# A change to a kernel

A Trainium2 kernel in raw Bass. Each change is traced through the code before it is run; then its result is given, and at the end why.

## The inputs

The reference program's inputs, by name, type and shape:

~~~text
x: float32 [64, 64, 256]
cond_512: float32 [64, 128]
L0_cond_down_project: float32 [256, 64]
L0_cond_down_gamma: float32 [128, 64]
L0_cond_down_beta: float32 [128, 64]
L0_cond_up_project: float32 [64, 256]
L0_cond_up_gamma: float32 [128, 256]
L0_cond_up_beta: float32 [128, 256]
L1_cond_weight: float32 [256, 256]
L1_cond_bias: float32 [256]
L1_cond_affine_w: float32 [256, 128]
L1_cond_affine_b: float32 [256]
~~~

## The kernel

This version passes the check below.

~~~python
from collections import namedtuple
from contextlib import ExitStack
import concourse.bass as bass
from concourse import mybir
ALU = mybir.AluOpType
ACT = mybir.ActivationFunctionType
F32 = mybir.dt.float32
F32R = mybir.dt.float32r
P = 128
Tile = namedtuple("Tile", "n parity half")
CLAMP = 256.0
EPS = 1e-8
def bass_cond_resid(nc, x, cond, down_project, down_gamma, down_beta, up_project, up_gamma, up_beta,
                    weight, bias, affine_w, affine_b, out):
    B, S, D = x.shape
    H = down_project.shape[1]
    C = cond.shape[1]
    DC = D // P
    T = 512
    TB = T // S
    TILES = B * S // T
    TJ = T // P
    HT = T // 2
    HB = TB // 2
    GAIN = float(C) ** -0.5
    WARM = 8
    assert H == P // 2 and C == P and DC == 2 and TILES >= 8 and TILES % 2 == 0
    x_tiles = x.rearrange("b s d -> (b s) d").rearrange("(t j p) d -> t p j d", p=P, j=TJ)
    out_tiles = out.rearrange("b s d -> (b s) d").rearrange("(t j p) d -> t p j d", p=P, j=TJ)
    with ExitStack() as ctx:
        def sb(name, shape, dt=F32):
            return ctx.enter_context(nc.sbuf_tensor(name, shape, dt))
        def psum(name, shape):
            return ctx.enter_context(nc.psum_tensor(name, shape, F32))
        def sem(name):
            return ctx.enter_context(nc.semaphore(name))
        ident = sb("ident", [P, P])
        ones = sb("ones", [P, H])
        ones_r = sb("ones_r", [P, P], F32R)
        cond_sb = sb("cond_sb", [B, C])
        condT = sb("condT", [C, B])
        dp_sb = sb("dp_sb", [P, DC, H])
        dgb_sb = sb("dgb_sb", [C, 2, H])
        up_sb = sb("up_sb", [P, D])
        up_hi = sb("up_hi", [P, D], F32R)
        up_lo = sb("up_lo", [P, D], F32R)
        ugb_sb = sb("ugb_sb", [C, 2, D])
        w_sb = sb("w_sb", [P, DC, D])
        wT = sb("wT", [P, DC, D])
        wT_sq = sb("wT_sq", [P, DC, D])
        aff_sb = sb("aff_sb", [P, DC, C])
        affT = sb("affT", [C, D])
        vec_rows = sb("vec_rows", [2 * DC, P])
        vec_cols = sb("vec_cols", [P, 2 * DC])
        down_tab = sb("down_tab", [P, 2, TILES, HB])
        up_tab = sb("up_tab", [P, 2, DC, B])
        style = sb("style", [P, DC, B])
        style_sq = sb("style_sq", [P, DC, B])
        demod = sb("demod", [P, DC, B])
        dm_q = sb("dm_q", [P, DC, B])
        dm_r = sb("dm_r", [P, DC, B])
        dm_t = sb("dm_t", [P, DC, B])
        x_nat = sb("x_nat", [P, 2, TJ, D])
        xT = sb("xT", [P, 2, DC, T])
        sum_sc = sb("sum_sc", [P, HT])
        act_hl = sb("act_hl", [P, 2, T], F32R)
        act_sum = sb("act_sum", [P, T])
        off_sc = sb("off_sc", [P, DC, T])
        x2 = sb("x2", [P, TILES, DC, T])
        xm = sb("xm", [P, 2, DC, T])
        z = sb("z", [P, 2, DC, T])
        out_nat = sb("out_nat", [P, TILES, TJ, D])
        ps_io = psum("ps_io", [P, 2 * T])
        ps_down = psum("ps_down", [P, 2, HT])
        pre = ps_down[:, 0]
        ps_sum = psum("ps_sum", [P, T])
        ps_up = psum("ps_up", [P, DC, T])
        ps_y = psum("ps_y", [P, DC, T])
        x_loaded = [sem(f"x_loaded{i}") for i in range(2)]
        out_stored = sem("out_stored")
        cond_in, dp_in, dgb_in, up_in = sem("cond_in"), sem("dp_in"), sem("dgb_in"), sem("up_in")
        ugb_in, w_in, aff_in, vec_in = sem("ugb_in"), sem("w_in"), sem("aff_in"), sem("vec_in")
        zeroed, ident_ready, ones_ready = sem("zeroed"), sem("ident_ready"), sem("ones_ready")
        condT_ps, condT_sb = sem("condT_ps"), sem("condT_sb")
        dtab_ps, dtab_sb = sem("dtab_ps"), sem("dtab_sb")
        utab_ps, utab_sb = sem("utab_ps"), sem("utab_sb")
        affT_ps, affT_sb = sem("affT_ps"), sem("affT_sb")
        wT_ps, wT_sb, wsq_ready = sem("wT_ps"), sem("wT_sb"), sem("wsq_ready")
        style_ps, style_sb, ssq_ready = sem("style_ps"), sem("style_sb"), sem("ssq_ready")
        norm_ps, norm_ready, root_done, newton = sem("norm_ps"), sem("norm_ready"), sem("root_done"), sem("newton")
        up_hi_ready, up_lo_ready = sem("up_hi_ready"), sem("up_lo_ready")
        xT_ps, xT_sb, x_doubled = sem("xT_ps"), sem("xT_sb"), sem("x_doubled")
        down_ps, down_scaled, pre_ready = sem("down_ps"), sem("down_scaled"), sem("pre_ready")
        hi_ready, lo_ready = sem("hi_ready"), sem("lo_ready")
        up_ps, up_scaled, up_added, act_sum_ready = sem("up_ps"), sem("up_scaled"), sem("up_added"), sem("act_sum_ready")
        off_scaled, x2_ready, xm_ready = sem("off_scaled"), sem("x2_ready"), sem("xm_ready")
        end_off_scaled, end_x2_ready, end_xm_ready = sem("end_off_scaled"), sem("end_x2_ready"), sem("end_xm_ready")
        y_ps = [sem(f"y_ps{c}") for c in range(DC)]
        y_scaled = [sem(f"y_scaled{c}") for c in range(DC)]
        y_capped = [sem(f"y_capped{c}") for c in range(DC)]
        z_ready = [sem(f"z_ready{c}") for c in range(DC)]
        z_ps, out_ready = sem("z_ps"), sem("out_ready")
        FIRST = 3
        PAIRS = (TILES - 1 - FIRST) // 2
        def steps(eng, step):
            def peeled(k):
                def tile(lag):
                    n = k - lag
                    return Tile(n, n % 2, n // 2) if 0 <= n < TILES else None
                step(tile, k)
            for k in range(FIRST):
                peeled(k)
            with eng.Fori(0, PAIRS) as pair:
                for u in range(2):
                    def tile(lag):
                        k = FIRST + u - lag
                        return Tile(2 * pair + k, k % 2, pair + k // 2)
                    step(tile, None)
            for k in range(FIRST + 2 * PAIRS, TILES + 3):
                peeled(k)
        def wait(eng, s, count):
            if not isinstance(count, int) or count > 0:
                eng.wait_ge(s, count)
        def at_end(t):
            return isinstance(t.n, int) and t.n == TILES - 1
        def per_batch(table):
            return table.unsqueeze(3).to_broadcast([P, table.shape[1], table.shape[2], S])
        def by_batch(tile):
            return tile.rearrange("p c (b s) -> p c b s", s=S)
        block = ctx.enter_context(nc.Block())
        @block.sync
        def _(sp):
            def load(n, parity):
                wait(sp, xT_ps, n - 1)
                sp.dma_start(x_nat[:, parity], x_tiles[n]).then_inc(x_loaded[parity], 16)
            load(0, 0)
            sp.dma_start(cond_sb[:], cond).then_inc(cond_in, 16)
            sp.dma_start(dp_sb[:], down_project.rearrange("(c p) h -> p c h", p=P)).then_inc(dp_in, 16)
            sp.dma_start(dgb_sb[:, 0], down_gamma).then_inc(dgb_in, 16)
            sp.dma_start(dgb_sb[:, 1], down_beta).then_inc(dgb_in, 16)
            load(1, 1)
            with sp.Fori(1, TILES // 2) as pair:
                for parity in range(2):
                    load(2 * pair + parity, parity)
            with sp.Fori(0, TILES) as n:
                sp.wait_ge(out_ready, n + 2)
                sp.dma_start(out_tiles[n], out_nat[:, n]).then_inc(out_stored, 16)
            sp.wait_ge(out_stored, 16 * TILES)
        @block.scalar
        def _(act):
            act.wait_ge(condT_ps, 1)
            act.activation(condT[:], ps_sum[:, 0:B], ACT.Copy).then_inc(condT_sb, 1)
            act.sem_inc(out_ready, 1)
            def evacuate_xT(t):
                act.wait_ge(xT_ps, t.n + 1)
                wait(act, down_ps, t.n - 1)
                act.activation(xT[:, t.parity].rearrange("p c t -> p (c t)"), ps_io[:], ACT.Copy).then_inc(xT_sb, 1)
            def double(t):
                act.activation(x2[:, t.n].rearrange("p c t -> p (c t)"), ps_io[:], ACT.Copy,
                               scale=2.0).then_inc(x_doubled, 1)
            def relu_high(t):
                act.wait_ge(pre_ready, t.n + 1)
                wait(act, up_ps, t.n - 1)
                act.activation(act_hl[0:H, t.parity, 0:HT], pre[0:H], ACT.Relu)
                act.activation(act_hl[H:P, t.parity, HT:T], pre[H:P], ACT.Relu).then_inc(hi_ready, 1)
            def evacuate_sum(t):
                act.wait_ge(up_ps, t.n + 1)
                wait(act, off_scaled, t.n)
                act.activation(act_sum[:], ps_sum[:], ACT.Copy).then_inc(act_sum_ready, 1)
            def evacuate_out(t):
                act.wait_ge(z_ps, t.n + 1)
                act.activation(out_nat[:, t.n].rearrange("p j d -> p (j d)"), ps_io[:], ACT.Copy).then_inc(out_ready, 1)
            def styles():
                act.wait_ge(affT_sb, 1)
                act.wait_ge(style_ps, 1)
                for c in range(DC):
                    last = act.activation(style[:, c], ps_sum[:, c * B:(c + 1) * B], ACT.Identity,
                                          bias=vec_cols[:, c:c + 1], scale=GAIN)
                last.then_inc(style_sb, 1)
            def evacuate_weight():
                act.wait_ge(wT_ps, 1)
                act.activation(wT[:].rearrange("p c o -> p (c o)"), ps_y[:, 0], ACT.Copy).then_inc(wT_sb, 1)
            def root():
                act.wait_ge(norm_ready, 1)
                act.activation(dm_t[:], dm_q[:], ACT.Sqrt).then_inc(root_done, 1)
            def demodulate(t, c):
                act.wait_ge(y_ps[c], t.n + 1)
                for b in range(TB):
                    tokens = ps_y[:, c, b * S:(b + 1) * S]
                    last = act.activation(tokens, tokens, ACT.Identity, bias=vec_cols[:, DC + c:DC + c + 1],
                                          scale=demod[:, c, bass.ds(t.n * TB + b, 1)])
                last.then_inc(y_scaled[c], 1)
            def step(tile, first):
                if first in (1, 2):
                    evacuate_sum(tile(1))
                if tile(-1):
                    evacuate_xT(tile(-1))
                if tile(1) and first not in (1, 2):
                    evacuate_sum(tile(1))
                if tile(0):
                    relu_high(tile(0))
                if first == 0:
                    styles()
                    evacuate_weight()
                if first == 1:
                    root()
                if tile(-1):
                    double(tile(-1))
                if first == 2:
                    act.wait_ge(newton, 5)
                if tile(2):
                    demodulate(tile(2), 0)
                if tile(3):
                    evacuate_out(tile(3))
            evacuate_xT(Tile(0, 0, 0))
            act.wait_ge(affT_ps, 1)
            act.activation(affT[:], ps_up[:, 1, 0:D], ACT.Copy)
            act.activation(vec_cols[:], ps_up[:, 1, D:D + 2 * DC], ACT.Copy).then_inc(affT_sb, 1)
            double(Tile(0, 0, 0))
            act.wait_ge(up_in, 32)
            act.activation(up_hi[:], up_sb[:], ACT.Copy).then_inc(up_hi_ready, 1)
            steps(act, step)
        @block.vector
        def _(dve):
            dve.memset(ones[:], 1.0)
            dve.memset(ones_r[:].bitcast(F32), 1.0).then_inc(ones_ready, 1)
            dve.wait_ge(dtab_ps, 1)
            for g in range(2):
                for half in range(2):
                    rows = slice(half * H, (half + 1) * H)
                    src = ps_y[rows, 1, g * B:(g + 1) * B].rearrange("p (t b) -> p t b", b=TB)
                    last = dve.tensor_copy(down_tab[rows, g], src[:, :, half * HB:(half + 1) * HB])
            last.then_inc(dtab_sb, 1)
            def tables():
                dve.wait_ge(utab_ps, 1)
                dve.tensor_copy(up_tab[:].rearrange("p g c b -> p (g c b)"), ps_up[:, 0, 0:2 * DC * B]).then_inc(utab_sb, 1)
                dve.wait_ge(utab_sb, 1)
            def add_eps():
                dve.wait_ge(norm_ps, 1)
                dve.tensor_scalar(dm_q[:].rearrange("p c b -> p (c b)"), ps_y[:, 1, 0:DC * B], EPS, None,
                                  ALU.add).then_inc(norm_ready, 1)
            def demodulation():
                dve.wait_ge(root_done, 1)
                dve.reciprocal(dm_r[:], dm_t[:]).then_inc(newton, 1)
                dve.wait_ge(newton, 1)
                dve.tensor_tensor(dm_t[:], dm_r[:], dm_r[:], ALU.mult).then_inc(newton, 1)
                dve.wait_ge(newton, 2)
                dve.tensor_tensor(dm_q[:], dm_t[:], dm_q[:], ALU.mult).then_inc(newton, 1)
                dve.wait_ge(newton, 3)
                dve.tensor_scalar(dm_t[:], dm_q[:], -0.5, 1.5, ALU.mult, ALU.add).then_inc(newton, 1)
                dve.wait_ge(newton, 4)
                dve.tensor_tensor(demod[:], dm_t[:], dm_r[:], ALU.mult).then_inc(newton, 1)
                dve.wait_ge(newton, 5)
            def scale_down(t):
                dve.wait_ge(down_ps, t.n + 1)
                wait(dve, pre_ready, t.n)
                for g, scaled in ((1, sum_sc[:]), (0, pre)):
                    tab = down_tab[:, g, t.n, :].unsqueeze(2).to_broadcast([P, HB, S])
                    last = dve.tensor_tensor(scaled.rearrange("p (b s) -> p b s", s=S),
                                             ps_down[:, g].rearrange("p (b s) -> p b s", s=S), tab, ALU.mult)
                last.then_inc(down_scaled, 1)
            def sum_down(t):
                dve.wait_ge(down_scaled, t.n + 1)
                dve.tensor_tensor(pre, pre, sum_sc[:], ALU.add).then_inc(pre_ready, 1)
            def relu_low(t):
                dve.wait_ge(hi_ready, t.n + 1)
                dve.scalar_tensor_tensor(out=act_hl[H:P, t.parity, 0:HT], in0=pre[0:H], scalar=0.0,
                                         in1=act_hl[0:H, t.parity, 0:HT].bitcast(F32), op0=ALU.max, op1=ALU.subtract)
                dve.scalar_tensor_tensor(out=act_hl[0:H, t.parity, HT:T], in0=pre[H:P], scalar=0.0,
                                         in1=act_hl[H:P, t.parity, HT:T].bitcast(F32), op0=ALU.max,
                                         op1=ALU.subtract).then_inc(lo_ready, 1)
            def scale_up(t):
                dve.wait_ge(up_ps, t.n + 1)
                dve.tensor_tensor(by_batch(ps_up[:]), by_batch(ps_up[:]), per_batch(up_tab[:, 0, :, bass.ds(t.n * TB, TB)]),
                                  ALU.mult).then_inc(up_scaled, 1)
            def add_up(t):
                dve.wait_ge(up_scaled, t.n + 1)
                dve.wait_ge(x_doubled, t.n + 1)
                dve.tensor_tensor(x2[:, t.n], ps_up[:], x2[:, t.n], ALU.add).then_inc(up_added, 1)
            def offset_share(t):
                dve.wait_ge(act_sum_ready, t.n + 1)
                dve.tensor_tensor(ps_sum[:].rearrange("p (b s) -> p b s", s=S),
                                  ps_sum[:].rearrange("p (b s) -> p b s", s=S),
                                  up_tab[:, 1, 1, t.n * TB:(t.n + 1) * TB].unsqueeze(2).to_broadcast([P, TB, S]),
                                  ALU.mult).then_inc(end_off_scaled, 1)
            def modulate_share(t):
                dve.wait_ge(end_off_scaled, 1)
                dve.wait_ge(up_added, t.n + 1)
                dve.tensor_tensor(x2[:, t.n, 1], ps_sum[:], x2[:, t.n, 1], ALU.add).then_inc(end_x2_ready, 1)
                dve.wait_ge(end_x2_ready, 1)
                wait(dve, y_ps[DC - 1], t.n - 1)
                dve.tensor_tensor(xm[:, t.parity, 1].rearrange("p (b s) -> p b s", s=S),
                                  x2[:, t.n, 1].rearrange("p (b s) -> p b s", s=S),
                                  style[:, 1, t.n * TB:(t.n + 1) * TB].unsqueeze(2).to_broadcast([P, TB, S]),
                                  ALU.mult).then_inc(end_xm_ready, 1)
            def demodulate(t, c):
                dve.wait_ge(y_ps[c], t.n + 1)
                tab = demod[:, c, bass.ds(t.n * TB, TB)].unsqueeze(2).to_broadcast([P, TB, S])
                tokens = ps_y[:, c].rearrange("p (b s) -> p b s", s=S)
                dve.tensor_tensor(tokens, tokens, tab, ALU.mult).then_inc(y_scaled[c], 1)
            def cap(t, c):
                dve.wait_ge(y_scaled[c], t.n + 1)
                shift = vec_cols[:, DC + c:DC + c + 1] if c == 1 else 0.0
                dve.tensor_scalar(ps_y[:, c], ps_y[:, c], shift, CLAMP, ALU.add, ALU.min).then_inc(y_capped[c], 1)
            def finish(t, c):
                dve.wait_ge(y_capped[c], t.n + 1)
                dve.scalar_tensor_tensor(out=z[:, t.parity, c], in0=ps_y[:, c], scalar=-CLAMP, in1=x2[:, t.n, c],
                                         op0=ALU.max, op1=ALU.add).then_inc(z_ready[c], 1)
            def step(tile, first):
                if first == 0:
                    dve.wait_ge(dtab_sb, 1)
                if first in (1, 2):
                    scale_up(tile(1))
                    add_up(tile(1))
                if tile(0):
                    scale_down(tile(0))
                if tile(3):
                    cap(tile(3), 1)
                if tile(0):
                    sum_down(tile(0))
                if tile(3):
                    finish(tile(3), 1)
                if first == 0:
                    tables()
                if first == 1:
                    add_eps()
                if first in (0, 1):
                    relu_low(tile(0))
                if tile(1) and first not in (1, 2):
                    scale_up(tile(1))
                    if at_end(tile(1)):
                        offset_share(tile(1))
                    add_up(tile(1))
                    if at_end(tile(1)):
                        modulate_share(tile(1))
                if first == 1:
                    demodulation()
                if tile(0) and first not in (0, 1):
                    relu_low(tile(0))
                if tile(2):
                    demodulate(tile(2), 1)
                    cap(tile(2), 0)
                    finish(tile(2), 0)
            steps(dve, step)
        @block.gpsimd
        def _(pool):
            pool.memset(ident[:], 0.0).then_inc(zeroed, 1)
            pool.wait_ge(zeroed, 1)
            pool.affine_select(out=ident[:], in_=ident[:], compare_op=ALU.not_equal, fill=1.0, base=0,
                               pattern=[[-1, P]], channel_multiplier=1).then_inc(ident_ready, 1)
            pool.dma_start(aff_sb[:], affine_w.rearrange("(c p) w -> p c w", p=P)).then_inc(aff_in, 16)
            pool.dma_start(vec_rows[0:DC], affine_b.rearrange("(c p) -> c p", p=P)).then_inc(vec_in, 16)
            pool.dma_start(vec_rows[DC:2 * DC], bias.rearrange("(c p) -> c p", p=P)).then_inc(vec_in, 16)
            pool.dma_start(up_sb[0:H, :], up_project).then_inc(up_in, 16)
            pool.dma_start(up_sb[H:P, :], up_project).then_inc(up_in, 16)
            pool.dma_start(ugb_sb[:, 0], up_gamma).then_inc(ugb_in, 16)
            pool.dma_start(ugb_sb[:, 1], up_beta).then_inc(ugb_in, 16)
            pool.dma_start(w_sb[:], weight.rearrange("(o p) c -> p o c", p=P)).then_inc(w_in, 16)
            def share(t):
                return 1 if at_end(t) else DC
            def weights():
                pool.wait_ge(up_hi_ready, 1)
                pool.tensor_tensor(up_lo[:], up_sb[:], up_hi[:].bitcast(F32), ALU.subtract).then_inc(up_lo_ready, 1)
                pool.wait_ge(style_sb, 1)
                pool.tensor_tensor(style_sq[:], style[:], style[:], ALU.mult).then_inc(ssq_ready, 1)
                pool.wait_ge(wT_sb, 1)
                pool.tensor_tensor(wT_sq[:], wT[:], wT[:], ALU.mult).then_inc(wsq_ready, 1)
                pool.wait_ge(utab_sb, 1)
            def offset(t):
                pool.wait_ge(act_sum_ready, t.n + 1)
                wait(pool, x2_ready, t.n)
                chunks = share(t)
                sums = by_batch(act_sum[:].unsqueeze(1).to_broadcast([P, chunks, T]))
                pool.tensor_tensor(by_batch(off_sc[:, 0:chunks]), sums,
                                   per_batch(up_tab[:, 1, 0:chunks, bass.ds(t.n * TB, TB)]),
                                   ALU.mult).then_inc(off_scaled, 1)
                pool.wait_ge(off_scaled, t.n + 1)
                pool.wait_ge(up_added, t.n + 1)
                pool.tensor_tensor(x2[:, t.n, 0:chunks], x2[:, t.n, 0:chunks], off_sc[:, 0:chunks],
                                   ALU.add).then_inc(x2_ready, 1)
            def modulate(t):
                pool.wait_ge(x2_ready, t.n + 1)
                wait(pool, y_ps[DC - 1], t.n - 1)
                chunks = share(t)
                pool.tensor_tensor(by_batch(xm[:, t.parity, 0:chunks]), by_batch(x2[:, t.n, 0:chunks]),
                                   per_batch(style[:, 0:chunks, bass.ds(t.n * TB, TB)]), ALU.mult).then_inc(xm_ready, 1)
            def step(tile, first):
                if first == 0:
                    weights()
                if tile(1):
                    offset(tile(1))
                    modulate(tile(1))
            steps(pool, step)
        @block.tensor
        def _(pe):
            def transpose_in(t):
                pe.wait_ge(x_loaded[t.parity], 16 * (t.half + 1))
                wait(pe, x_doubled, t.n)
                wait(pe, out_ready, t.n - 3)
                for c in range(DC):
                    for j in range(TJ):
                        last = pe.transpose(ps_io[:, c * T + j * P:c * T + (j + 1) * P],
                                            x_nat[:, t.parity, j, c * P:(c + 1) * P], ident[:])
                last.then_inc(xT_ps, 1)
            def down(t):
                pe.wait_ge(xT_sb, t.n + 1)
                wait(pe, hi_ready, t.n)
                wait(pe, lo_ready, t.n)
                for g in range(2):
                    for c in range(DC):
                        for half in range(2):
                            last = pe.matmul(ps_down[half * H:(half + 1) * H, g],
                                             dp_sb[:, c] if g == 0 else ones[:],
                                             xT[:, t.parity, c, half * HT:(half + 1) * HT],
                                             start=(c == 0), stop=(c == DC - 1))
                last.then_inc(down_ps, 1)
            def up(t):
                pe.wait_ge(hi_ready, t.n + 1)
                pe.wait_ge(lo_ready, t.n + 1)
                wait(pe, up_added, t.n)
                wait(pe, act_sum_ready, t.n)
                for c in range(DC):
                    pe.matmul(ps_up[:, c], up_hi[:, c * P:(c + 1) * P], act_hl[:, t.parity], start=True, stop=False)
                    pe.matmul(ps_up[:, c], up_lo[:, c * P:(c + 1) * P], act_hl[:, t.parity], start=False, stop=True)
                pe.matmul(ps_sum[:], ones_r[:], act_hl[:, t.parity], start=True, stop=True).then_inc(up_ps, 1)
            def linear(t, o):
                pe.wait_ge(xm_ready, t.n + 1)
                if at_end(t):
                    pe.wait_ge(end_xm_ready, 1)
                wait(pe, z_ready[o], t.n)
                for c in range(DC):
                    last = pe.matmul(ps_y[:, o], wT[:, c, o * P:(o + 1) * P], xm[:, t.parity, c],
                                     start=(c == 0), stop=(c == DC - 1))
                last.then_inc(y_ps[o], 1)
            def transpose_out(t):
                pe.wait_ge(x_doubled, min(t.n + 5, TILES) if isinstance(t.n, int) else t.n + 5)
                pe.wait_ge(out_ready, t.n + 1)
                for c in range(DC):
                    pe.wait_ge(z_ready[c], t.n + 1)
                    for j in range(TJ):
                        last = pe.transpose(ps_io[:, j * D + c * P:j * D + (c + 1) * P],
                                            z[:, t.parity, c, j * P:(j + 1) * P], ident[:])
                last.then_inc(z_ps, 1)
            def keep_busy(count):
                for _ in range(count):
                    pe.matmul(ps_y[:, 0, 0:P], ident[:], ident[:], start=True, stop=True)
            pe.wait_ge(ident_ready, 1)
            keep_busy(WARM)
            pe.wait_ge(cond_in, 16)
            pe.transpose(ps_sum[:, 0:B], cond_sb[:], ident[0:B, 0:B]).then_inc(condT_ps, 1)
            transpose_in(Tile(0, 0, 0))
            pe.wait_ge(condT_sb, 1)
            pe.wait_ge(dgb_in, 32)
            for g in range(2):
                for half in range(2):
                    last = pe.matmul(ps_y[half * H:(half + 1) * H, 1, g * B:(g + 1) * B], dgb_sb[:, g], condT[:],
                                     start=True, stop=True)
            last.then_inc(dtab_ps, 1)
            pe.wait_ge(aff_in, 16)
            pe.wait_ge(vec_in, 32)
            for c in range(DC):
                pe.transpose(ps_up[:, 1, c * P:(c + 1) * P], aff_sb[:, c], ident[:])
            pe.transpose(ps_up[:, 1, D:D + 2 * DC], vec_rows[:], ident[0:2 * DC, 0:2 * DC]).then_inc(affT_ps, 1)
            def tables():
                pe.wait_ge(ugb_in, 32)
                for g in range(2):
                    for c in range(DC):
                        last = pe.matmul(ps_up[:, 0, (g * DC + c) * B:(g * DC + c + 1) * B],
                                         ugb_sb[:, g, c * P:(c + 1) * P], condT[:], start=True, stop=True)
                last.then_inc(utab_ps, 1)
                pe.wait_ge(affT_sb, 1)
                for c in range(DC):
                    last = pe.matmul(ps_sum[:, c * B:(c + 1) * B], affT[:, c * P:(c + 1) * P], condT[:],
                                     start=True, stop=True)
                last.then_inc(style_ps, 1)
            def transpose_weight():
                pe.wait_ge(w_in, 16)
                for c in range(DC):
                    for o in range(DC):
                        last = pe.transpose(ps_y[:, 0, c * D + o * P:c * D + (o + 1) * P],
                                            w_sb[:, o, c * P:(c + 1) * P], ident[:])
                last.then_inc(wT_ps, 1)
            def norms():
                pe.wait_ge(wsq_ready, 1)
                pe.wait_ge(ssq_ready, 1)
                pe.wait_ge(dtab_sb, 1)
                for o in range(DC):
                    for c in range(DC):
                        last = pe.matmul(ps_y[:, 1, o * B:(o + 1) * B], wT_sq[:, c, o * P:(o + 1) * P],
                                         style_sq[:, c], start=(c == 0), stop=(c == DC - 1))
                last.then_inc(norm_ps, 1)
            def step(tile, first):
                if first == 0:
                    pe.wait_ge(dp_in, 16)
                    pe.wait_ge(ones_ready, 1)
                if first == 1:
                    pe.wait_ge(up_lo_ready, 1)
                    pe.wait_ge(utab_sb, 1)
                    pe.wait_ge(style_sb, 1)
                if first in (1, 2):
                    up(tile(1))
                if tile(0):
                    down(tile(0))
                if tile(-1):
                    transpose_in(tile(-1))
                if first == 0:
                    tables()
                    transpose_weight()
                if first == 1:
                    norms()
                    keep_busy(6)
                if tile(1) and first not in (1, 2):
                    up(tile(1))
                if first == 2:
                    pe.wait_ge(wT_sb, 1)
                    pe.wait_ge(norm_ready, 1)
                if tile(2):
                    for o in range(DC):
                        linear(tile(2), o)
                if tile(3):
                    transpose_out(tile(3))
            steps(pe, step)
_INS = ['x', 'cond_512', 'L0_cond_down_project', 'L0_cond_down_gamma', 'L0_cond_down_beta', 'L0_cond_up_project',
        'L0_cond_up_gamma', 'L0_cond_up_beta', 'L1_cond_weight', 'L1_cond_bias', 'L1_cond_affine_w',
        'L1_cond_affine_b']
_OUTS = [((64, 64, 256), 'float32')]
def kernel(**inputs):
    import numpy as _np
    import concourse.bacc as _bacc
    from concourse import mybir as _mybir
    from concourse.bass_utils import run_bass_kernel_spmd as _run
    nc = _bacc.Bacc("TRN2", target_bir_lowering=False, num_devices=1)
    arrays, args = {}, []
    for name in _INS:
        a = _np.ascontiguousarray(inputs[name])
        arrays[f"in_{name}_dram"] = a
        args.append(nc.dram_tensor(f"in_{name}_dram", a.shape, _mybir.dt.from_np(a.dtype), kind="ExternalInput").ap())
    for i, (shape, dtype) in enumerate(_OUTS):
        dt = _mybir.dt.from_np(_np.dtype(dtype))
        args.append(nc.dram_tensor(f"out_{i}_dram", shape, dt, kind="ExternalOutput").ap())
    bass_cond_resid(nc, *args)
    r = _run(nc, [arrays], core_ids=[0])
    return r.results[0]["out_0_dram"]
~~~

## The check

Each version is built for the chip and then run in the instruction-level simulator with its race detector on. The run must end, and the outputs must be finite and agree with the reference within bounds. A version can fail by a data race, a semaphore race, a deadlock, NaN or inf, wrong values, a read of memory that it has not written, or a refusal by the build. The simulator fills memory that was never written with NaN and refuses most reads of bytes that still belong to an earlier tile. The race detector takes semaphore waits and drains, with what follows from them, as order. Queue order serves between TensorE's matmuls and transposes, except in the row-tile case below; on another engine it does not order a compute instruction's write after an earlier compute instruction's read, whatever the distance. It also counts as data races, when nothing orders them, two engines on one PSUM bank and 32-partition quadrant, reads included; two matmuls from different row tiles of one tiling mode into one bank and quadrant; and two Pool instructions in which different Q7 cores both read or both write the same 16 partitions, the cores being counted from each operand's start partition. A wait on an engine's compute instruction covers its earlier compute instructions. Most reads of SBUF or PSUM bytes last written under another tensor's name are refused, padding included.

## Change 1, to the kernel above

~~~diff
--- before.py
+++ after.py
@@ -102,31 +102,36 @@
         z_ps, out_ready = sem("z_ps"), sem("out_ready")
         FIRST = 3
         PAIRS = (TILES - 1 - FIRST) // 2
-        def steps(eng, step):
-            def peeled(k):
-                def tile(lag):
-                    n = k - lag
-                    return Tile(n, n % 2, n // 2) if 0 <= n < TILES else None
-                step(tile, k)
-            for k in range(FIRST):
-                peeled(k)
+        LAST = TILES - 1
+        assert FIRST + 2 * PAIRS == LAST
+        def at(n):
+            return Tile(n, n % 2, n // 2)
+        def steady(eng, step):
             with eng.Fori(0, PAIRS) as pair:
                 for u in range(2):
                     def tile(lag):
                         k = FIRST + u - lag
                         return Tile(2 * pair + k, k % 2, pair + k // 2)
-                    step(tile, None)
-            for k in range(FIRST + 2 * PAIRS, TILES + 3):
-                peeled(k)
+                    step(tile)
         def wait(eng, s, count):
             if not isinstance(count, int) or count > 0:
                 eng.wait_ge(s, count)
-        def at_end(t):
-            return isinstance(t.n, int) and t.n == TILES - 1
+        def shared(t):
+            return isinstance(t.n, int) and t.n >= TILES - 2
+        def shares(t):
+            return t.n - (TILES - 3)
         def per_batch(table):
             return table.unsqueeze(3).to_broadcast([P, table.shape[1], table.shape[2], S])
         def by_batch(tile):
             return tile.rearrange("p c (b s) -> p c b s", s=S)
+        def chunk_by_batch(chunk):
+            return chunk.rearrange("p (b s) -> p b s", s=S)
+        def chunk_per_batch(table):
+            return table.unsqueeze(2).to_broadcast([P, table.shape[1], S])
+        def y_bank(t, c):
+            if isinstance(t.n, int) and t.n == LAST:
+                return ps_down[:].rearrange("p g t -> p (g t)") if c == 0 else ps_sum[:]
+            return ps_y[:, c]
         block = ctx.enter_context(nc.Block())
         @block.sync
         def _(sp):
@@ -142,10 +147,14 @@
             with sp.Fori(1, TILES // 2) as pair:
                 for parity in range(2):
                     load(2 * pair + parity, parity)
-            with sp.Fori(0, TILES) as n:
+            with sp.Fori(0, LAST) as n:
                 sp.wait_ge(out_ready, n + 2)
                 sp.dma_start(out_tiles[n], out_nat[:, n]).then_inc(out_stored, 16)
-            sp.wait_ge(out_stored, 16 * TILES)
+            for part in range(2):
+                sp.wait_ge(out_ready, TILES + 1 + part)
+                blocks = slice(part * TJ // 2, (part + 1) * TJ // 2)
+                sp.dma_start(out_tiles[LAST][:, blocks], out_nat[:, LAST, blocks]).then_inc(out_stored, 16)
+            sp.wait_ge(out_stored, 16 * (TILES + 1))
         @block.scalar
         def _(act):
             act.wait_ge(condT_ps, 1)
@@ -170,6 +179,10 @@
             def evacuate_out(t):
                 act.wait_ge(z_ps, t.n + 1)
                 act.activation(out_nat[:, t.n].rearrange("p j d -> p (j d)"), ps_io[:], ACT.Copy).then_inc(out_ready, 1)
+            def evacuate_last(part):
+                act.wait_ge(z_ps, TILES + part)
+                act.activation(out_nat[:, LAST, part * TJ // 2:(part + 1) * TJ // 2].rearrange("p j d -> p (j d)"),
+                               ps_io[:, part * T:(part + 1) * T], ACT.Copy).then_inc(out_ready, 1)
             def styles():
                 act.wait_ge(affT_sb, 1)
                 act.wait_ge(style_ps, 1)
@@ -190,36 +203,48 @@
                     last = act.activation(tokens, tokens, ACT.Identity, bias=vec_cols[:, DC + c:DC + c + 1],
                                           scale=demod[:, c, bass.ds(t.n * TB + b, 1)])
                 last.then_inc(y_scaled[c], 1)
-            def step(tile, first):
-                if first in (1, 2):
-                    evacuate_sum(tile(1))
-                if tile(-1):
-                    evacuate_xT(tile(-1))
-                if tile(1) and first not in (1, 2):
-                    evacuate_sum(tile(1))
-                if tile(0):
-                    relu_high(tile(0))
-                if first == 0:
-                    styles()
-                    evacuate_weight()
-                if first == 1:
-                    root()
-                if tile(-1):
-                    double(tile(-1))
-                if first == 2:
-                    act.wait_ge(newton, 5)
-                if tile(2):
-                    demodulate(tile(2), 0)
-                if tile(3):
-                    evacuate_out(tile(3))
-            evacuate_xT(Tile(0, 0, 0))
+            evacuate_xT(at(0))
             act.wait_ge(affT_ps, 1)
             act.activation(affT[:], ps_up[:, 1, 0:D], ACT.Copy)
             act.activation(vec_cols[:], ps_up[:, 1, D:D + 2 * DC], ACT.Copy).then_inc(affT_sb, 1)
-            double(Tile(0, 0, 0))
+            double(at(0))
             act.wait_ge(up_in, 32)
             act.activation(up_hi[:], up_sb[:], ACT.Copy).then_inc(up_hi_ready, 1)
-            steps(act, step)
+            evacuate_xT(at(1))
+            relu_high(at(0))
+            styles()
+            evacuate_weight()
+            double(at(1))
+            evacuate_sum(at(0))
+            evacuate_xT(at(2))
+            relu_high(at(1))
+            root()
+            double(at(2))
+            evacuate_sum(at(1))
+            evacuate_xT(at(3))
+            relu_high(at(2))
+            double(at(3))
+            act.wait_ge(newton, 5)
+            demodulate(at(0), 0)
+            def step(tile):
+                evacuate_xT(tile(-1))
+                evacuate_sum(tile(1))
+                relu_high(tile(0))
+                double(tile(-1))
+                demodulate(tile(2), 0)
+                evacuate_out(tile(3))
+            steady(act, step)
+            evacuate_sum(at(LAST - 1))
+            relu_high(at(LAST))
+            demodulate(at(LAST - 2), 0)
+            evacuate_sum(at(LAST))
+            evacuate_out(at(LAST - 3))
+            demodulate(at(LAST - 1), 0)
+            demodulate(at(LAST - 1), 1)
+            evacuate_out(at(LAST - 2))
+            evacuate_out(at(LAST - 1))
+            for part in range(2):
+                evacuate_last(part)
         @block.vector
         def _(dve):
             dve.memset(ones[:], 1.0)
@@ -279,69 +304,112 @@
                 dve.tensor_tensor(x2[:, t.n], ps_up[:], x2[:, t.n], ALU.add).then_inc(up_added, 1)
             def offset_share(t):
                 dve.wait_ge(act_sum_ready, t.n + 1)
-                dve.tensor_tensor(ps_sum[:].rearrange("p (b s) -> p b s", s=S),
-                                  ps_sum[:].rearrange("p (b s) -> p b s", s=S),
-                                  up_tab[:, 1, 1, t.n * TB:(t.n + 1) * TB].unsqueeze(2).to_broadcast([P, TB, S]),
+                dve.tensor_tensor(chunk_by_batch(ps_sum[:]), chunk_by_batch(ps_sum[:]),
+                                  chunk_per_batch(up_tab[:, 1, 1, t.n * TB:(t.n + 1) * TB]),
                                   ALU.mult).then_inc(end_off_scaled, 1)
-            def modulate_share(t):
-                dve.wait_ge(end_off_scaled, 1)
+            def add_share(t):
+                dve.wait_ge(end_off_scaled, shares(t))
                 dve.wait_ge(up_added, t.n + 1)
                 dve.tensor_tensor(x2[:, t.n, 1], ps_sum[:], x2[:, t.n, 1], ALU.add).then_inc(end_x2_ready, 1)
-                dve.wait_ge(end_x2_ready, 1)
+            def modulate_share(t):
+                dve.wait_ge(end_x2_ready, shares(t))
                 wait(dve, y_ps[DC - 1], t.n - 1)
-                dve.tensor_tensor(xm[:, t.parity, 1].rearrange("p (b s) -> p b s", s=S),
-                                  x2[:, t.n, 1].rearrange("p (b s) -> p b s", s=S),
-                                  style[:, 1, t.n * TB:(t.n + 1) * TB].unsqueeze(2).to_broadcast([P, TB, S]),
+                dve.tensor_tensor(chunk_by_batch(xm[:, t.parity, 1]), chunk_by_batch(x2[:, t.n, 1]),
+                                  chunk_per_batch(style[:, 1, t.n * TB:(t.n + 1) * TB]),
                                   ALU.mult).then_inc(end_xm_ready, 1)
             def demodulate(t, c):
                 dve.wait_ge(y_ps[c], t.n + 1)
-                tab = demod[:, c, bass.ds(t.n * TB, TB)].unsqueeze(2).to_broadcast([P, TB, S])
-                tokens = ps_y[:, c].rearrange("p (b s) -> p b s", s=S)
-                dve.tensor_tensor(tokens, tokens, tab, ALU.mult).then_inc(y_scaled[c], 1)
-            def cap(t, c):
+                tokens = chunk_by_batch(y_bank(t, c))
+                dve.tensor_tensor(tokens, tokens, chunk_per_batch(demod[:, c, bass.ds(t.n * TB, TB)]),
+                                  ALU.mult).then_inc(y_scaled[c], 1)
+            def cap(t, c, biased):
                 dve.wait_ge(y_scaled[c], t.n + 1)
-                shift = vec_cols[:, DC + c:DC + c + 1] if c == 1 else 0.0
-                dve.tensor_scalar(ps_y[:, c], ps_y[:, c], shift, CLAMP, ALU.add, ALU.min).then_inc(y_capped[c], 1)
+                dve.tensor_scalar(y_bank(t, c), y_bank(t, c), 0.0 if biased else vec_cols[:, DC + c:DC + c + 1], CLAMP,
+                                  ALU.add, ALU.min).then_inc(y_capped[c], 1)
             def finish(t, c):
                 dve.wait_ge(y_capped[c], t.n + 1)
-                dve.scalar_tensor_tensor(out=z[:, t.parity, c], in0=ps_y[:, c], scalar=-CLAMP, in1=x2[:, t.n, c],
+                dve.scalar_tensor_tensor(out=z[:, t.parity, c], in0=y_bank(t, c), scalar=-CLAMP, in1=x2[:, t.n, c],
                                          op0=ALU.max, op1=ALU.add).then_inc(z_ready[c], 1)
-            def step(tile, first):
-                if first == 0:
-                    dve.wait_ge(dtab_sb, 1)
-                if first in (1, 2):
-                    scale_up(tile(1))
-                    add_up(tile(1))
-                if tile(0):
-                    scale_down(tile(0))
-                if tile(3):
-                    cap(tile(3), 1)
-                if tile(0):
-                    sum_down(tile(0))
-                if tile(3):
-                    finish(tile(3), 1)
-                if first == 0:
-                    tables()
-                if first == 1:
-                    add_eps()
-                if first in (0, 1):
-                    relu_low(tile(0))
-                if tile(1) and first not in (1, 2):
-                    scale_up(tile(1))
-                    if at_end(tile(1)):
-                        offset_share(tile(1))
-                    add_up(tile(1))
-                    if at_end(tile(1)):
-                        modulate_share(tile(1))
-                if first == 1:
-                    demodulation()
-                if tile(0) and first not in (0, 1):
-                    relu_low(tile(0))
-                if tile(2):
-                    demodulate(tile(2), 1)
-                    cap(tile(2), 0)
-                    finish(tile(2), 0)
-            steps(dve, step)
+            def last_chunk():
+                c = DC - 1
+                dve.wait_ge(y_ps[c], TILES)
+                halves = [slice(part * HT, (part + 1) * HT) for part in range(2)]
+                for part in range(2):
+                    tokens = chunk_by_batch(y_bank(at(LAST), c)[:, halves[part]])
+                    first = LAST * TB + part * HB
+                    dve.tensor_tensor(tokens, tokens, chunk_per_batch(demod[:, c, first:first + HB]),
+                                      ALU.mult).then_inc(y_scaled[c], 1)
+                for part in range(2):
+                    tokens = y_bank(at(LAST), c)[:, halves[part]]
+                    dve.wait_ge(y_scaled[c], TILES + part)
+                    dve.tensor_scalar(tokens, tokens, vec_cols[:, DC + c:DC + c + 1], CLAMP, ALU.add,
+                                      ALU.min).then_inc(y_capped[c], 1)
+                for part in range(2):
+                    dve.wait_ge(y_capped[c], TILES + part)
+                    dve.scalar_tensor_tensor(out=z[:, LAST % 2, c, halves[part]],
+                                             in0=y_bank(at(LAST), c)[:, halves[part]], scalar=-CLAMP,
+                                             in1=x2[:, LAST, c, halves[part]], op0=ALU.max,
+                                             op1=ALU.add).then_inc(z_ready[c], 1)
+            dve.wait_ge(dtab_sb, 1)
+            scale_down(at(0))
+            sum_down(at(0))
+            tables()
+            relu_low(at(0))
+            scale_up(at(0))
+            add_up(at(0))
+            scale_down(at(1))
+            sum_down(at(1))
+            add_eps()
+            relu_low(at(1))
+            demodulation()
+            scale_up(at(1))
+            add_up(at(1))
+            scale_down(at(2))
+            sum_down(at(2))
+            relu_low(at(2))
+            demodulate(at(0), 1)
+            cap(at(0), 0, biased=True)
+            cap(at(0), 1, biased=False)
+            finish(at(0), 0)
+            def step(tile):
+                scale_down(tile(0))
+                finish(tile(3), 1)
+                sum_down(tile(0))
+                scale_up(tile(1))
+                add_up(tile(1))
+                relu_low(tile(0))
+                demodulate(tile(2), 1)
+                cap(tile(2), 0, biased=True)
+                cap(tile(2), 1, biased=False)
+                finish(tile(2), 0)
+            steady(dve, step)
+            scale_down(at(LAST))
+            finish(at(LAST - 3), 1)
+            sum_down(at(LAST))
+            scale_up(at(LAST - 1))
+            offset_share(at(LAST - 1))
+            add_up(at(LAST - 1))
+            relu_low(at(LAST))
+            add_share(at(LAST - 1))
+            cap(at(LAST - 2), 0, biased=True)
+            modulate_share(at(LAST - 1))
+            finish(at(LAST - 2), 0)
+            demodulate(at(LAST - 2), 1)
+            cap(at(LAST - 2), 1, biased=False)
+            finish(at(LAST - 2), 1)
+            scale_up(at(LAST))
+            offset_share(at(LAST))
+            add_up(at(LAST))
+            add_share(at(LAST))
+            modulate_share(at(LAST))
+            cap(at(LAST - 1), 0, biased=True)
+            cap(at(LAST - 1), 1, biased=True)
+            finish(at(LAST - 1), 0)
+            finish(at(LAST - 1), 1)
+            demodulate(at(LAST), 0)
+            cap(at(LAST), 0, biased=False)
+            finish(at(LAST), 0)
+            last_chunk()
         @block.gpsimd
         def _(pool):
             pool.memset(ident[:], 0.0).then_inc(zeroed, 1)
@@ -357,7 +425,7 @@
             pool.dma_start(ugb_sb[:, 1], up_beta).then_inc(ugb_in, 16)
             pool.dma_start(w_sb[:], weight.rearrange("(o p) c -> p o c", p=P)).then_inc(w_in, 16)
             def share(t):
-                return 1 if at_end(t) else DC
+                return 1 if shared(t) else DC
             def weights():
                 pool.wait_ge(up_hi_ready, 1)
                 pool.tensor_tensor(up_lo[:], up_sb[:], up_hi[:].bitcast(F32), ALU.subtract).then_inc(up_lo_ready, 1)
@@ -384,13 +452,17 @@
                 chunks = share(t)
                 pool.tensor_tensor(by_batch(xm[:, t.parity, 0:chunks]), by_batch(x2[:, t.n, 0:chunks]),
                                    per_batch(style[:, 0:chunks, bass.ds(t.n * TB, TB)]), ALU.mult).then_inc(xm_ready, 1)
-            def step(tile, first):
-                if first == 0:
-                    weights()
-                if tile(1):
-                    offset(tile(1))
-                    modulate(tile(1))
-            steps(pool, step)
+            weights()
+            for n in range(FIRST - 1):
+                offset(at(n))
+                modulate(at(n))
+            def step(tile):
+                offset(tile(1))
+                modulate(tile(1))
+            steady(pool, step)
+            for n in range(LAST - 1, TILES):
+                offset(at(n))
+                modulate(at(n))
         @block.tensor
         def _(pe):
             def transpose_in(t):
@@ -424,13 +496,17 @@
                     pe.matmul(ps_up[:, c], up_lo[:, c * P:(c + 1) * P], act_hl[:, t.parity], start=False, stop=True)
                 pe.matmul(ps_sum[:], ones_r[:], act_hl[:, t.parity], start=True, stop=True).then_inc(up_ps, 1)
             def linear(t, o):
-                pe.wait_ge(xm_ready, t.n + 1)
-                if at_end(t):
-                    pe.wait_ge(end_xm_ready, 1)
-                wait(pe, z_ready[o], t.n)
-                for c in range(DC):
-                    last = pe.matmul(ps_y[:, o], wT[:, c, o * P:(o + 1) * P], xm[:, t.parity, c],
-                                     start=(c == 0), stop=(c == DC - 1))
+                if not isinstance(t.n, int) or t.n < LAST:
+                    wait(pe, z_ready[o], t.n)
+                elif o == 1:
+                    pe.wait_ge(end_x2_ready, shares(t))
+                for i, c in enumerate(reversed(range(DC)) if shared(t) else range(DC)):
+                    if c == 0:
+                        pe.wait_ge(xm_ready, t.n + 1)
+                    elif shared(t):
+                        pe.wait_ge(end_xm_ready, shares(t))
+                    last = pe.matmul(y_bank(t, o), wT[:, c, o * P:(o + 1) * P], xm[:, t.parity, c],
+                                     start=(i == 0), stop=(i == DC - 1))
                 last.then_inc(y_ps[o], 1)
             def transpose_out(t):
                 pe.wait_ge(x_doubled, min(t.n + 5, TILES) if isinstance(t.n, int) else t.n + 5)
@@ -441,14 +517,24 @@
                         last = pe.transpose(ps_io[:, j * D + c * P:j * D + (c + 1) * P],
                                             z[:, t.parity, c, j * P:(j + 1) * P], ident[:])
                 last.then_inc(z_ps, 1)
-            def keep_busy(count):
+            def transpose_last():
+                pe.wait_ge(out_ready, LAST + 1)
+                pe.wait_ge(z_ready[0], TILES)
+                for part in range(2):
+                    pe.wait_ge(z_ready[1], TILES + part)
+                    for c in range(DC):
+                        for j in range(part * TJ // 2, (part + 1) * TJ // 2):
+                            last = pe.transpose(ps_io[:, j * D + c * P:j * D + (c + 1) * P],
+                                                z[:, LAST % 2, c, j * P:(j + 1) * P], ident[:])
+                    last.then_inc(z_ps, 1)
+            def keep_busy(count, bank):
                 for _ in range(count):
-                    pe.matmul(ps_y[:, 0, 0:P], ident[:], ident[:], start=True, stop=True)
+                    pe.matmul(bank[:, 0:P], ident[:], ident[:], start=True, stop=True)
             pe.wait_ge(ident_ready, 1)
-            keep_busy(WARM)
+            keep_busy(WARM, ps_y[:, 0])
             pe.wait_ge(cond_in, 16)
             pe.transpose(ps_sum[:, 0:B], cond_sb[:], ident[0:B, 0:B]).then_inc(condT_ps, 1)
-            transpose_in(Tile(0, 0, 0))
+            transpose_in(at(0))
             pe.wait_ge(condT_sb, 1)
             pe.wait_ge(dgb_in, 32)
             for g in range(2):
@@ -489,37 +575,48 @@
                         last = pe.matmul(ps_y[:, 1, o * B:(o + 1) * B], wT_sq[:, c, o * P:(o + 1) * P],
                                          style_sq[:, c], start=(c == 0), stop=(c == DC - 1))
                 last.then_inc(norm_ps, 1)
-            def step(tile, first):
-                if first == 0:
-                    pe.wait_ge(dp_in, 16)
-                    pe.wait_ge(ones_ready, 1)
-                if first == 1:
-                    pe.wait_ge(up_lo_ready, 1)
-                    pe.wait_ge(utab_sb, 1)
-                    pe.wait_ge(style_sb, 1)
-                if first in (1, 2):
-                    up(tile(1))
-                if tile(0):
-                    down(tile(0))
-                if tile(-1):
-                    transpose_in(tile(-1))
-                if first == 0:
-                    tables()
-                    transpose_weight()
-                if first == 1:
-                    norms()
-                    keep_busy(6)
-                if tile(1) and first not in (1, 2):
-                    up(tile(1))
-                if first == 2:
-                    pe.wait_ge(wT_sb, 1)
-                    pe.wait_ge(norm_ready, 1)
-                if tile(2):
-                    for o in range(DC):
-                        linear(tile(2), o)
-                if tile(3):
-                    transpose_out(tile(3))
-            steps(pe, step)
+            pe.wait_ge(dp_in, 16)
+            pe.wait_ge(ones_ready, 1)
+            down(at(0))
+            transpose_in(at(1))
+            tables()
+            transpose_weight()
+            pe.wait_ge(up_lo_ready, 1)
+            pe.wait_ge(utab_sb, 1)
+            pe.wait_ge(style_sb, 1)
+            up(at(0))
+            down(at(1))
+            transpose_in(at(2))
+            norms()
+            pe.wait_ge(wT_sb, 1)
+            keep_busy(6, ps_y[:, 0])
+            up(at(1))
+            down(at(2))
+            transpose_in(at(3))
+            pe.wait_ge(norm_ready, 1)
+            for o in range(DC):
+                linear(at(0), o)
+            def step(tile):
+                down(tile(0))
+                transpose_in(tile(-1))
+                up(tile(1))
+                for o in range(DC):
+                    linear(tile(2), o)
+                transpose_out(tile(3))
+            steady(pe, step)
+            down(at(LAST))
+            up(at(LAST - 1))
+            for o in range(DC):
+                linear(at(LAST - 2), o)
+            up(at(LAST))
+            transpose_out(at(LAST - 3))
+            for o in range(DC):
+                linear(at(LAST - 1), o)
+            transpose_out(at(LAST - 2))
+            for o in range(DC):
+                linear(at(LAST), o)
+            transpose_out(at(LAST - 1))
+            transpose_last()
 _INS = ['x', 'cond_512', 'L0_cond_down_project', 'L0_cond_down_gamma', 'L0_cond_down_beta', 'L0_cond_up_project',
         'L0_cond_up_gamma', 'L0_cond_up_beta', 'L1_cond_weight', 'L1_cond_bias', 'L1_cond_affine_w',
         'L1_cond_affine_b']
~~~

### Trace

1. Diff in order.
- `steps`/`peeled` become `at`, `steady` and hand-written prologues and epilogues. With TILES=8: FIRST=3, PAIRS=2, LAST=7, so the loop covers k=3..6.
- `shared` is true for tiles 6 and 7; `shares` gives 1 and 2. `y_bank` puts tile 7's products in `ps_down` (c=0) and `ps_sum` (c=1).
- SP: seven whole stores, then two half stores of tile 7; final count 16*9.
- ACT: `evacuate_last`, new epilogue order, ACT demodulates both chunks of tile 6.
- DVE: `add_share` split from `modulate_share`; `cap(.,1)` moves one step earlier; `last_chunk` works in halves.
- Pool: `share` is 1 chunk for tiles 6 and 7.
- PE: `linear` has new waits and chunk order; `transpose_last`; `keep_busy` takes a bank; `up(at(LAST))` precedes `transpose_out(at(LAST-3))` and `linear(at(LAST-1))`.

2. Store counts. `act.sem_inc(out_ready, 1)` gives 1, and tile n's evacuation gives n+2. SP's loop reaches n=6 with wait 8. `evacuate_last` gives 9 and 10, matching `TILES + 1 + part`. Nine stores give 144 = 16*9. `z_ps` is 7 after tile 6, then 8 and 9, matching `TILES + part`. Part 0 covers j=0,1, which is columns 0..511 of `ps_io`, one bank. PE then writes columns 512..1023, the other bank, while ACT reads the first. No shared bank.

3. Prologue. `norms()` writes `ps_y[:,1]` after `dtab_sb`, and `linear(0,1)` comes after `norm_ready`, so DVE's read by `add_eps` is closed. `keep_busy(6, ps_y[:,0])` now follows `wT_sb`, so ACT's weight read is finished. `up(0)` follows `utab_sb` and `style_sb`, closing the reads of `ps_up[:,0]` and `ps_sum`. `affT_sb`, waited for in `tables()`, closes `ps_up[:,1]`.

4. Steady trip k=3. DVE runs `scale_down(3)`, `finish(0,1)`, `sum_down(3)`, `scale_up(2)`, `add_up(2)`, `relu_low(3)`, `demodulate(1,1)`, `cap(1,0)`, `cap(1,1)`, `finish(1,0)`. `cap(1,1)` waits y_scaled[1]≥2, which the preceding demodulate supplies. `finish(0,1)` waits y_capped[1]≥1, from the prologue cap. PE's `linear(1,1)` waits z_ready[1]≥1, supplied by `finish(0,1)`, earlier in the same step than the demodulate. Counts line up for k=6 too: `finish(3,1)` gives 4, needed by `linear(4,1)`.

5. z reuse. `finish(7)` writes z parity 1, last read by `transpose_out(5)`. PE issues `linear(7)` after that transpose, and the finish depends on y_ps of tile 7; TensorE matmuls complete in program order. Tile 6's z follows `linear(6)`, issued after `transpose_out(4)`. Closed.

6. Do two engines increment `y_scaled[1]` unordered? DVE takes it to 6 with tile 5. ACT's tile 6 increment follows y_ps[1]≥7; `linear(6,1)` waits z_ready[1]≥6, which follows `cap(5,1)`'s wait for 6. DVE waits 7 in `cap(6,1)` before `last_chunk` adds 8 and 9. The order is complete.

7. Does tile 7's use of `ps_down` and `ps_sum` collide? `up(7)` on PE waits hi_ready≥8 and lo_ready≥8, so the readers of `ps_down` are done before `linear(7,0)`. `linear(7,1)` does `pe.wait_ge(end_x2_ready, shares(t))` = 2, after `add_share(7)`, which itself follows ACT's `evacuate_sum(7)` through act_sum_ready≥8. Both closed.

8. `ps_sum` now has an extra DVE user for tile 6. Before the change only tile 7 had the share, and nothing overwrote `ps_sum` afterwards. Now `offset_share(6)` rewrites it in place and `add_share(6)` reads it: `dve.tensor_tensor(x2[:, t.n, 1], ps_sum[:], x2[:, t.n, 1], ALU.add).then_inc(end_x2_ready, 1)`. Next `up(7)` executes `pe.matmul(ps_sum[:], ones_r[:], act_hl[:, t.parity], start=True, stop=True)`. What holds that matmul behind the read?
`up(7)` waits hi_ready≥8, lo_ready≥8, up_added≥7, act_sum_ready≥7; its body is unchanged by the diff.
DVE order: `scale_up(6)`, `offset_share(6)`, `add_up(6)` (up_added 7), `relu_low(7)` (lo_ready 8), then `add_share(6)`.
The latest DVE instruction covered by those waits is `relu_low(7)`, directly before `add_share(6)`. So `offset_share(6)` is covered and `add_share(6)` is not.

9. Could an earlier PE wait cover it transitively? Between `up(6)` and `up(7)` PE runs `linear(5,0)` and `linear(5,1)`. Tile 5 is not shared (5 < 6), so they wait only xm_ready≥6, z_ready[0]≥5 and z_ready[1]≥5. `finish(4,0)` ran at k=6 and `finish(4,1)` before `sum_down(7)`; Pool's xm_ready 6 is `modulate(5)`. ACT's hi_ready 8 is `relu_high(7)`, behind pre_ready 8, also before `add_share(6)`. The first PE wait on end_x2_ready or end_xm_ready is in `linear(6)`, after `up(7)`. In the other direction, `add_share(6)` waits only end_off_scaled≥1 and up_added≥7, neither of which implies `up(7)`. The accesses are unordered: PE write against DVE read, same bank, all quadrants. The Trainium skill's PSUM page says a TensorE write and a VectorE read of one bank and quadrant must be kept apart, with a collision error and wrong data otherwise. The four `ps_up` matmuls ahead of the `ps_sum` matmul may supply time, but not order.

10. Remaining places. Deadlock: PE `up(7)` needs nothing later than `relu_low(7)`; `linear(6)` needs `finish(5,*)` and end_xm_ready 1, which needs y_ps[1]≥5; `transpose_out(4)` needs x_doubled 8 and out_ready 5. ACT's `evacuate_sum(7)` needs up_ps 8 and off_scaled 7, both reachable. No cycle. `xm` for tile 7 overwrites tile 5's after y_ps[1]≥6. Pool's chunk 0 and DVE's chunk 1 of x2 and xm are different bytes. Reversed accumulation in `linear` has start on i=0 and stop on i=1, consistent. Halved operands in `last_chunk` keep fp32 and one PSUM tensor input each; z and x2 are SBUF. Legal.

11. Weighing: counts, allocation and operand rules hold, and no earlier race or hang appears. The unordered pair on `ps_sum` exists on every schedule as far as waits are concerned, so a detector that accepts only waits as order should report it. The forecast is a data race between `add_share(6)` on VectorE and the `ps_sum` matmul of `up(7)`.

Verdict before the run: it fails with a data race (chance of passing: 5 in 100).

### Result

The version failed with a data race.

~~~text
PsumBankConflict: PSUM bank conflict (core 0): PE WRITE(ps_sum) and the earlier DVE READ(ps_sum) both use PSUM bank 3, partitions 0-31, and nothing orders them: the earlier instruction is DVE instruction #94 and engine PE is only synchronized with DVE instructions through #93.
Prior Instruction I-637 : DVE TensorTensor wait:S[up_added]>=7 out=[dt.float32@x2_set+6656:[[8192, 128], [1, 512]]] in=[dt.float32@ps_sum_set:[[512, 128], [1, 512]], dt.float32@x2_set+6656:[[8192, 128], [1, 512]]] op=AluOpType.add  update:S[end_x2_ready]++1
Current Instruction I-1127 :  PE Matmult out=[dt.float32@ps_sum_set:[[512, 128], [1, 512]]] in=[dt.float32r@act_hl_set+512:[[1024, 128], [1, 512]], dt.float32r@ones_r_set:[[128, 128], [1, 128]]] start_tensor_calc=True stop_tensor_calc=True tile_size=(128, 128) tile_position=(0, 0)  update:S[up_ps]++1
~~~

## Trying a fix

Steps 8 and 9 found this fault. The message's DVE #94 is `add_share(6)`, waiting `up_added`>=7, and the PE write is the `ps_sum` matmul of `up(7)`; PE is synchronized only through #93, `relu_low(7)`. A repair must put a PE wait on `end_x2_ready`>=1 before that matmul.

~~~diff
--- before.py
+++ after.py
@@ -609,4 +609,5 @@
             for o in range(DC):
                 linear(at(LAST - 2), o)
+            pe.wait_ge(end_x2_ready, shares(at(LAST - 1)))
             up(at(LAST))
             transpose_out(at(LAST - 3))
~~~

The wait counts 1, which only `add_share(6)` supplies, so its read of `ps_sum` precedes `up(7)`. That share needs `end_off_scaled` 1 and `up_added` 7, both reachable without `up(7)`, so no cycle forms. The second increment of `end_x2_ready` comes after `scale_up(7)` has waited for `up_ps` 8, hence after the new wait. The remaining risk is a second fault in the reordered ending, such as the half-tile semaphore counts; the counts recounted there agree. Chance of passing: 86 in 100.

The patched version passed the check.

The run confirms that PE's wait on `end_x2_ready` removes the race; the patched version was not run on a chip. It cures the fault but orders more than needed: the four `ps_up` matmuls of `up(7)` also wait, though `add_share(6)` does not touch `ps_up`. "A repair must put a PE wait" is too strong: moving `add_share(6)` ahead of `relu_low(7)` would let `lo_ready` cover it. A wait directly before the `ps_sum` matmul would also serve.

## Why change 1 failed

In the passing kernel only tile 7 was shared. Tile 6's last `ps_sum` reader was ACT's `evacuate_sum`, covered by `act_sum_ready`, and no matmul wrote `ps_sum` after tile 7's share.

The printed check supplies the rule. On a chip, a matmul landing before the read would also replace tile 6's offset, so harm is possible whenever timing allows; not run.

The trace in hindsight. Steps 8 and 9 decided it, and both hold: step 8 compared the waits of `up(7)` with the order on VectorE, and step 9 looked for an indirect cover and for order in the opposite direction. The counts hold on recounting: 9 stores give 144, and tile 7's `out_ready` values are 9 and 10. The patched version keeps the rest of the code and adds one wait, so its pass supports, within the simulator, the closures in steps 2 to 7 and 10, among them the reuse of `ps_down` and `ps_sum` for tile 7's products. No second fault showed.

To carry over. When a special case of the last tile that works in place in a PSUM bank is widened to an earlier tile, list the waits before the next matmul into that bank and check that they cover its new last reader, not merely an instruction issued just before it.
